# A change to a kernel

A Trainium2 kernel in raw Bass. Each change is traced through the code before it is run; then its result is given, and at the end why.

## The inputs

From the reference program:

~~~python
kernel_name = 'mk_decoder_preln_d1_seqx_r4_8a4c88'
~~~

The reference program's inputs, by name, type and shape:

~~~text
x: float32 [4, 1024, 256]
ctx_1024: float32 [4, 154, 256]
L0_attn_W_in: float32 [256, 1024]
L0_attn_conv_w: float32 [512, 4]
L0_attn_conv_b: float32 [512]
L0_attn_W_x: float32 [512, 32]
L0_attn_W_dt: float32 [512, 512]
L0_attn_b_dt: float32 [512]
L0_attn_A_log: float32 [512, 16]
L0_attn_D: float32 [512]
L0_attn_W_out: float32 [512, 256]
L0_xattn_hW: float32 [256, 256]
L0_xattn_hb: float32 [256]
L0_xattn_cW: float32 [256, 256]
L0_xattn_cb: float32 [256]
L0_xattn_qW: float32 [256, 256]
L0_xattn_qb: float32 [256]
L0_xattn_kW: float32 [256, 256]
L0_xattn_kb: float32 [256]
L0_xattn_vW: float32 [256, 256]
L0_xattn_vb: float32 [256]
L0_xattn_oW: float32 [256, 256]
L0_xattn_ob: float32 [256]
L0_ffn_norm_weight: float32 [256]
L0_ffn_gate_weight: bfloat16 [8, 256]
L0_ffn_gate_bias: bfloat16 [8]
L0_ffn_mlp1_weight: bfloat16 [8, 512, 256]
L0_ffn_mlp1_bias: bfloat16 [8, 512]
L0_ffn_mlp2_weight: bfloat16 [8, 256, 256]
L0_ffn_mlp2_bias: bfloat16 [8, 256]
~~~

## The kernel

This version passes the check below. Parts that the changes do not touch are left out, as marked.

~~~python
from collections import namedtuple
from contextlib import ExitStack
import concourse.bass as bass
from concourse import mybir
F32 = mybir.dt.float32
BF16 = mybir.dt.bfloat16
U32 = mybir.dt.uint32
ACT = mybir.ActivationFunctionType
ALU = mybir.AluOpType
AX_X = mybir.AxisListType.X
P = 128
HALF = 512
# ... lines 13 to 16 left out
def decoder_layer(nc, t, out):
    B, S, D = t["x"].shape
    DI = t["W_dt"].shape[0]
    N = t["A_log"].shape[1]
# ... lines 21 to 23 left out
    I = t["mlp2_wT"].shape[1]
    LK = t["ctxT"].shape[1] // B
    DK, CT, TT = D // P, DI // P, S // P
    NH = S // HALF
    TH = TT // NH
    KEYS = LK // 2
    ALLK = B * LK
    assert NH == 2 and DK == 2 and I == 2 * P and LK % 2 == 0 and KEYS <= P and E * NH == N
# ... lines 32 to 34 left out
    vod = nc.dram_tensor("vo_rows", (B * KEYS, 2 * D), F32, kind="Internal").ap()
# ... lines 36 to 42 left out
    with ExitStack() as ctx:
        def sb(name, shape, dt=F32):
            return ctx.enter_context(nc.sbuf_tensor(name, shape, dt))
        def sem(name):
            return ctx.enter_context(nc.semaphore(name))
        w_in = sb("w_in", [P, DK, 2 * DI])
        w_dt = sb("w_dt", [P, CT, DI])
        w_out = sb("w_out", [P, CT, D])
        w_x = sb("w_x", [P, CT, 2 * N])
        conv_w = sb("conv_w_sb", [P, CT, KTAPS])
        chan = sb("chan", [P, 3, CT])
        a_neg = sb("a_neg", [P, CT * N])
        w1 = sb("w1", [P, E * DK * 2 * I], BF16)
        w2 = sb("w2", [P, E * 2 * D])
        bias1 = sb("bias1", [P, E * 4])
        bias2 = sb("bias2", [64, D])
        gate_w = sb("gate_w", [P, DK, E], BF16)
# ... lines 60 to 70 stand in the diff
        shift = sb("shift", [P, 4 + CT])
        cap_bias = shift[:, 4:4 + CT]
        xt = sb("xt", [P, TT, D])
        xnT = sb("xnT", [P, DK, S])
        nfT = sb("nfT", [P, DK, S], BF16)
        xc = sb("xc", [P, CT, S])
        dt = sb("dt", [P, CT, S])
        dtu = sb("dtu", [P, CT, S])
        b_bc = sb("b_bc", [P, NH, HALF])
        c_tok = sb("c_tok", [P, TT, N])
        stage = sb("stage", [P, TT, DI])
        xn_a = stage[:, :, D:2 * D]
        xn_c = stage[:, :, 0:D]
# ... lines 84 to 103 left out
        evicted = work[:, 9216:10240].rearrange("p (e t) -> p e t", e=2)
# ... lines 105 to 159 left out
        assert o[0] <= CTX_AT
        cT = work[:, CTX_AT:CTX_AT + DK * ALLK].rearrange("p (k f) -> p k f", k=DK)
        kT = [work[:, CTX_AT + DK * ALLK:CTX_AT + (DK + 1) * ALLK], wbc[:, :, :].rearrange("p a t -> p (a t)")[:, 0:ALLK]]
        assert 6912 + TH * D <= CTX_AT + DK * ALLK and CTX_AT + (DK + 1) * ALLK <= 8704
        z_kept_in = [work[:, 8704:8704 + CT * P].rearrange("p (d t) -> p d t", d=CT),
                     mix[:, :].bitcast(F32).rearrange("p (d t) -> p d t", d=CT)]
        vT = kT
        flat_res = res[:, :, :].rearrange("p a d -> p (a d)")
        flat_kq = kq[:, :, :].rearrange("p k f -> p (k f)")
        ctxT = [[mix[:, 0:2 * (ALLK // 2)].bitcast(F32), flat_kq],
                [wbc[:, :, :].rearrange("p a t -> p (a t)")[:, 640:640 + ALLK // 2],
                 w_qo[:, :, :].rearrange("p k d -> p (k d)")[:, 0:ALLK // 2]]]
# ... lines 172 to 178 stand in the diff
        ps = ctx.enter_context(nc.psum_tensor("ps", [P, 8, HALF], F32))
# ... lines 180 to 186 stand in the diff
            else:
                bank = HT_BANKS + (d % 2) * 2 if alone else HT_BANKS
            return ps[:, bank:bank + 2, :].rearrange("p a t -> p (a t)")
        w_first = sem("w_first")
        w_early = sem("w_early")
        w_fold = sem("w_fold")
        w_late = sem("w_late")
        passed = sem("passed")
        consts = sem("consts")
        shift_set = sem("shift_set")
        act_scaled = sem("act_scaled")
        dve_scaled = sem("dve_scaled")
# ... lines 199 to 236 left out
        hT_used = sem("hT_used")
        evict_ready = sem("evict_ready")
        evict_added = sem("evict_added")
# ... lines 240 to 301 left out
            tail += tiles_of("N", c) + [("G", 0, c), ("CT", 0, c)]
# ... lines 303 to 327 left out
        class Phase:
# ... lines 329 to 345 left out
            def bank(self, job):
                return ps[:, self.banks[self.jobs.index(job)], :]
# ... lines 348 to 370 left out
        def wait_apart(eng, sem, value):
            eng.wait_ge(sem, value)
            eng.sem_inc(passed, 1)
# ... lines 374 to 380 left out
        KCH = ALLK // 2
# ... lines 382 to 403 left out
        def state(b, hf, it, par):
            return b * N + hf * (N // 2) + it * 2 + par
        def down_banks(b):
            return (6, 2) if b is None else (6, 6)
        ITS = N // 4
        DBU_CREDIT, SCAN_CREDIT, HT_CREDIT, HT_READY_CREDIT = 8, 4, HT_BANKS, 16
# ... lines 410 to 412 left out
        Added = namedtuple("Added", "gate_product linear_product accumulate finalize skip gated_product scan")
# ... lines 414 to 453 left out
        def _(sp):
# ... lines 455 to 487 left out
                    sp.dma_start(ctxT[k][c], t["ctxT"][k * P:(k + 1) * P, c * KCH:(c + 1) * KCH]).then_inc(w_fold, 16)
            for i, name in enumerate(("qb", "cb", "kb", "vb")):
                sp.dma_start(fbias[:, i, :], t[name].rearrange("(k p) -> p k", p=P),
                              allow_slow_non_contiguous=True).then_inc(w_fold, 16)
            sp.dma_start(ob_row, t["ob"].rearrange("(a f) -> a f", a=1)).then_inc(w_fold, 16)
            def load_b(b, hf, it, par):
                wait_apart(sp, dbu_ready, state(b, hf, it, par) * CT + CT)
                sp.dma_start(b_bcs[par].rearrange("p (o t) -> p o t", o=1),
                             bd[bass.ds(state(b, hf, it, par), 1), :].partition_broadcast(P)
                             ).then_inc(b_loaded[par], 16)
            def phases(ph):
                r, b, n = ph.c_row, ph.a_row, ph.n_row
# ... lines 500 to 505 stand in the diff
                def store_left(i):
                    ph.wait_taken(sp, ("ZL", i, 0))
                    sp.dma_start(zd[b % 2][:, :, Z_LEFT[i] * HALF:Z_LEFT[i] * HALF + P],
                                 evicted[:, i, :].rearrange("p (d t) -> p d t", d=CT)).then_inc(open_stored, 16)
                if r is not None and n is not None:
                    ph.wait_mm(sp, ("Y", CT - 1, NH - 1))
                    sp.sem_inc(passed, 1)
                    load_x(n, xn_a, x_next_in)
                if r is None:
                    ph.wait_taken(sp, z_head[CT - 1])
                    sp.dma_start(zd[0][:, :, 0:HALF], soft[:, 0:CT, :]).then_inc(z_head_stored, 16)
                    ph.wait_taken(sp, z_head[CT])
# ... lines 518 to 545 left out
                if r is not None:
                    done, cols = (NH - 1, slice(0, S)) if b is not None else (0, slice(0, HALF))
                    ph.wait_taken(sp, ("CT", 0, done))
                    sp.dma_start(combd[bass.ds(r * E, E), cols], rows[32:32 + E, cols]).then_inc(comb_stored, 16)
                    wait_apart(sp, comb_stored, r * 16 + 16)
            def loop(b, bp):
# ... lines 552 to 567 left out
                def store_early(n):
                    first, _, end = folds_of(n)
                    for i in range(first, end):
# ... lines 571 to 575 left out
                        if what == "ZL":
                            src = (z_kept_in[0].rearrange("p d t -> p (d t)") if buf == 0 else evicted[:, a - 2, :])
# ... lines 578 to 622 left out
                if bp is None:
# ... lines 624 to 633 left out
                    for i in range(2):
                        sp.dma_start(vod[i * 2 * KEYS:(i + 1) * 2 * KEYS, :].rearrange("(b p) f -> p b f", p=KEYS),
# ... lines 636 to 657 left out
            sp.wait_ge(out_stored, B * 2 * 16 + STORE_CREDIT)
        @block.gpsimd
        def _(pool):
            pool.sem_inc(dbu_ready, DBU_CREDIT)
            pool.sem_inc(aw_ready, EX_CREDIT)
            pool.sem_inc(evict_added, EVICTED)
            for i, value in enumerate((-LIMIT, ALPHA / 2 * LIMIT, 2 * LIMIT, STEP_CAP)):
                pool.memset(shift[:, i:i + 1], value).then_inc(shift_set, 1)
            pool.memset(ident[:, :], 0.0).then_inc(consts, 1)
            pool.memset(ones, 1.0).then_inc(consts, 1)
            pool.memset(minus_half[:, :], -0.5).then_inc(consts, 1)
            pool.iota(iota[:, 0, :], [[1, E]], base=0, channel_multiplier=0,
                      allow_small_or_imprecise_dtypes=True).then_inc(consts, 1)
            pool.wait_ge(consts, 1)
# ... lines 672 to 678 stand in the diff
                pool.wait_ge(ve_ready[n], row * NH + c + 1)
                pool.tensor_tensor((rstd_next if apart else rstd)[:, tiles], (ve_next if apart else ve)[:, tiles],
                                   minus_half[:, tiles], ALU.pow).then_inc(rstd_ready[n], 1)
            def step_input(ph, i):
                _, d, c = steps[i]
                cols = slice(c * HALF, (c + 1) * HALF)
                ph.wait_taken(pool, steps[i])
                pool.tensor_tensor(dtu[:, d, cols], dt[:, d, cols], xc[:, d, cols], ALU.mult).then_inc(dtu_ready[0], 1)
            def first_product(b, d):
                pool.wait_ge(dtu_ready[0], b * POOL_STEPS + d * NH + NH)
                state_product(b * N, 0, d)
            def last_product(b, c):
# ... lines 691 to 750 left out
                add_first()
                state_product(b * N + 1, 1, 2)
                state_product(b * N + 1, 1, 3)
                weigh_first()
            def state_product(w, par, d):
                pool.wait_ge(hT_ready, (w - 1) * TT + HT_READY_CREDIT)
                pool.tensor_tensor(slot(par, d), dtu[:, d, :], b_bcs[par], ALU.mult).then_inc(dbu_ready, 1)
            def loop(b, bp, run=True):
                def weigh(hf, it, par):
                    ex_a = gated_a[1 - par]
                    pool.wait_ge(wbc_loaded[1 - par], (bp * 2 * ITS + hf * ITS + it) * 16 + 16 * par)
                    pool.wait_ge(both_a, state(bp, hf, it, par) * 2 + HALF_CREDIT)
# ... lines 763 to 774 stand in the diff
                        return
                    w = state(b, hf, it, par)
                    pool.wait_ge(b_loaded[par], (b * 2 * ITS + hf * ITS + it) * 16 + 16)
                    for d in range(CT):
                        state_product(w, par, d)
                    add_evicted(hf, it, par)
                    if bp is not None:
                        weigh(hf, it, par)
                def gate(c):
                    ph, cols = phase_after(b), slice(c * HALF, (c + 1) * HALF)
                    for d in range(CT // 2):
                        ph.wait_taken(pool, ("Y", d, c))
                        wait_apart(pool, gate_ready, b * CT * NH + c * CT + d + 1)
# ... lines 788 to 801 left out
        def _(act):
# ... lines 803 to 805 left out
            def scale_weights():
# ... lines 807 to 809 left out
                act.activation(a_neg[:, :], a_neg[:, :], ACT.Copy, scale=-1.0).then_inc(act_scaled, 1)
            def keep_folded(first, last_one):
                act.wait_ge(w_fold, (FOLD_LOADS + 1) * 16)
                for i in range(first, last_one):
                    what, k, c = early_jobs[i]
                    bank = ps[:, FOLD_BANKS[i % 2], :]
# ... lines 816 to 821 left out
                    if what == "ZL":
                        last = act.activation(z_kept_in[0].rearrange("p d t -> p (d t)") if k == 1 else evicted[:, k - 2, :],
                                              bank, ACT.Copy)
                    elif what == "TN":
                        last = act.activation(xnT[:, k, c * HALF:(c + 1) * HALF], bank, ACT.Copy)
                    elif what in ("PX", "PZ"):
                        last = act.activation(z_kept_in[buf], bank.rearrange("p (d t) -> p d t", d=CT), ACT.Copy)
                    elif what == "WQH":
                        act.activation(wqh[:, k, :], bank[:, 0:D], ACT.Copy)
# ... lines 831 to 835 left out
                    elif what == "KQ":
                        for i in range(B // 2):
                            last = act.activation(kq_all[c * (B // 2) + i][:, k * LK:(k + 1) * LK],
                                                  bank[:, i * LK:(i + 1) * LK], ACT.Copy)
                    elif what == "KROW":
                        last = act.activation(k_row[:, keys], bank[0:1, 0:KCH], ACT.Copy)
                    elif what == "WQO":
                        last = act.activation(w_qo[:, k, :], bank[:, 0:D], ACT.Copy)
                    elif what == "OROW":
                        last = act.activation(o_row[0:1, :], bank[0:1, 0:D], ACT.Copy)
                    else:
                        last = act.activation(vo_all[k // 4][:, k % 4 * D:(k % 4 + 1) * D], bank[0:KEYS, 0:D], ACT.Copy)
                    last.then_inc(fold_kept, 1)
            def phases(ph):
                r, b, n_row = ph.c_row, ph.a_row, ph.n_row
                def conv_in(d):
                    for c in halves:
                        ph.wait_mm(act, ("X", d, c))
                        act.activation(dtu[:, d, c * HALF:(c + 1) * HALF], ph.bank(("X", d, c)), ACT.Copy
# ... lines 855 to 871 left out
                def keep_z_head(jobs):
                    for i, job in jobs:
                        ph.wait_mm(act, job)
                        act.activation(soft[:, i, :], ph.bank(job), ACT.Copy).then_inc(act_freed, 1)
# ... lines 876 to 884 left out
                    ph.wait_mm(act, steps[i])
                    act.activation(soft[:, i, :], ph.bank(steps[i]), ACT.Relu, scale=-1.0, bias=cap_bias[:, d:d + 1]
                                   ).then_inc(cap_ready, 1)
                    act.wait_ge(cap_ready, b * CT * NH + i + 1)
                    act.activation(soft[:, i, :], soft[:, i, :], ACT.Exp, scale=-1.0, bias=shift[:, 3:4]
                                   ).then_inc(soft_exp, 1)
                    act.wait_ge(soft_exp, b * CT * NH + i + 1)
                    act.activation(soft[:, i, :], soft[:, i, :], ACT.Ln, bias=1.0).then_inc(soft_ready, 1)
                def opening_decay(d):
                    ph.wait_taken(act, steps[d * NH + NH - 1])
                    decay(b, r is None, 0, 0, 0, d, opening=r is not None)
                def keep_rows(c):
                    ph.wait_mm(act, ("CT", 0, c))
# ... lines 898 to 904 stand in the diff
                    _, k, c = job
                    ph.wait_mm(act, job)
                    act.activation(dst[:, k, c * HALF:(c + 1) * HALF], ph.bank(job), ACT.Copy).then_inc(act_freed, 1)
                def keep_probs(k, c):
                    job = ("PT", k, c)
                    ph.wait_mm(act, job)
                    act.activation(probsT[0:KEYS, k, c * HALF:(c + 1) * HALF], ph.bank(job)[0:KEYS, :],
                                   ACT.Copy).then_inc(act_freed, 1)
                def keep_bc():
                    ph.wait_mm(act, ("B", 0, 0))
                    act.activation(bc_sb, ph.bank(("B", 0, 0))[:, 0:QUARTER], ACT.Copy).then_inc(act_freed, 1)
                def sum_squares(c):
                    for a in range(c * TH, (c + 1) * TH):
# ... lines 918 to 923 left out
                def experts_in(c):
                    act.wait_ge(w_late, 7 * 16)
                    for job in tiles_of("N", c):
                        ph.wait_mm(act, job)
                        act.activation(nfT[:, job[1], c * HALF:(c + 1) * HALF], ph.bank(job), ACT.Copy,
                                       scale=norm_w[:, job[1]:job[1] + 1]).then_inc(act_freed, 1)
                def keep_normed(kind, dst, c):
                    for job in tiles_of(kind, c):
                        ph.wait_mm(act, job)
                        act.activation(dst[:, job[1], c * HALF:(c + 1) * HALF], ph.bank(job), ACT.Copy
# ... lines 934 to 985 left out
                else:
                    old, new = loop(r, r - 1 if r > 0 else None, False), loop(b, r, False)
                    if r > 0:
                        old.late_linear(1, ITS, 0)
                        old.clip(state(r - 1, 1, ITS, 0) * 2)
                    old.evict(1, ITS, 0)
                    act.preload_act_table(ACT.Silu)
                    for c in halves:
                        old.gate_silus(c, range(CT))
# ... lines 995 to 1095 left out
                act.activation(decay_in(d, alone, opening), dt[:, d, :], ACT.Exp,
                               scale=a_neg[:, bass.ds(it * 2 + (d * N + hf * (N // 2) + par), 1)]
                               ).then_inc(exp_ready, 1)
            def loop(b, bp, run=True):
                if bp is not None and run:
                    act.wait_ge(shift_set, 3)
                    act.wait_ge(dve_scaled, 3)
                nxt = b is not None and bp is not None and b + 1 < B
                def evict(hf, it, par):
                    w = state(b, hf, it, par) - 1
                    n = it * 2 + (hf * (N // 2) + par - 1)
                    if hf == 0 and isinstance(it, int) and it == 0:
                        if b == 0:
# ... lines 1109 to 1118 stand in the diff
                    bank = ps[:, GATE_BANK, :]
                    def relu():
                        wait_apart(act, p1_ready, s * 4 + (j * 2 + 1))
                        act.activation(bank, bank, ACT.Relu, scale=-1.0,
                                       bias=bias1[:, bass.ds(it * 8 + (par * 4 + j), 1)]).then_inc(both_gate, 1)
                    def tanh_neg():
                        wait_apart(act, both_gate, s * 2 + (j + 1))
                        act.activation(gate_t[:, j, :], bank, ACT.Tanh, scale=-ALPHA / 2, bias=shift[:, 1:2]
                                       ).then_inc(both_tanh, 1)
                        wait_apart(act, both_tanh, s * 2 + (j + 1))
                        act.activation(bank, bank, ACT.Identity, bias=shift[:, 0:1]).then_inc(both_neg, 1)
                    return relu, tanh_neg
                def keep_z(hf, it, par):
                    n = z_job(b, hf, it, par)
                    wait_apart(act, z_stored, n * 16 + Z_CREDIT)
                    wait_apart(act, z_ready, n + 1)
                    act.activation(z_kept_in[1], ps[:, 0, :].rearrange("p (d t) -> p d t", d=CT), ACT.Copy
                                   ).then_inc(z_kept, 1)
                def gate_silus(c, tiles):
                    wait_apart(act, z_loaded[c], b * 16 + 16)
                    for d in tiles:
                        act.activation(dt[:, d, c * HALF:(c + 1) * HALF], soft[:, c * CT + d, :], ACT.Silu
                                       ).then_inc(gate_ready, 1)
# ... lines 1142 to 1148 stand in the diff
                    bank = ps[:, LINEAR_BANK, :]
                    turning = isinstance(it, int) and it * 2 + par == 0
                    col = 4 * E - 1 if turning else it * 8 + (par * 4 - 1)
                    wait_apart(act, p1_ready, state(bp, hf, it, par) * 4)
                    act.activation(bank, bank, ACT.Relu, scale=-1.0, bias=bias1[:, bass.ds(col, 1)]
                                   ).then_inc(both_linear, 1)
                def linear_in(hf, it, par, j):
                    bank = ps[:, LINEAR_BANK, :]
                    wait_apart(act, p1_ready, state(bp, hf, it, par) * 4 + (j * 2 + 2))
                    act.activation(bank, bank, ACT.Relu, scale=-1.0,
                                   bias=bias1[:, bass.ds(it * 8 + (par * 4 + 2 + j), 1)]).then_inc(both_linear, 1)
                def clip(n):
                    bank = ps[:, LINEAR_BANK, :]
# ... lines 1162 to 1203 left out
                def expert_only(hf, it, par, begin=True, end=True):
# ... lines 1205 to 1208 left out
                    for j in range(0 if begin else 1, 2 if end else 1):
# ... lines 1210 to 1212 left out
                        act.activation(ex_g[:, j, :], ps[:, GATE_BANK, :], ACT.Relu, scale=-1.0,
# ... lines 1214 to 1217 left out
                        act.activation(ex_l[:, j, :], ps[:, LINEAR_BANK, :], ACT.Relu, scale=-1.0,
# ... lines 1219 to 1228 left out
                if b is None:
                    ph = phase_between(B)
                    for hf in halves:
# ... lines 1232 to 1234 left out
                        act.activation(rows[32:32 + E, hf * HALF:(hf + 1) * HALF], ph.bank(("CT", 0, hf))[0:E, :], ACT.Copy
                                       ).then_inc(act_freed, 1)
                        if hf == 1:
                            ph.wait_taken(act, ("CT", 0, 1))
                            act.dma_start(combd[bass.ds(bp * E, E), HALF:S], rows[32:32 + E, HALF:S]
                                          ).then_inc(comb_stored, 16)
                        expert_only(hf, 0, 0, begin=hf == 1)
                        if hf == 0:
                            for job in tiles_of("N", 1):
                                ph.wait_mm(act, job)
                                act.activation(nfT[:, job[1], HALF:S], ph.bank(job), ACT.Copy,
# ... lines 1246 to 1280 left out
        def _(dve):
# ... lines 1282 to 1287 left out
            dve.sem_inc(hT_used, HT_CREDIT)
# ... lines 1289 to 1322 left out
            def phases(ph):
# ... lines 1324 to 1456 left out
                    add_tile("V", 7)
                    expert_input(0)
                    ph.wait_taken(dve, ("V", TT - 1, 0))
                    norm_stats(ph, 2, xt, 1)
                    route_scores(ph, 0)
                    norm_apply(ph, 2, xt, xc16, x16_ready, 1)
                    route_ranks(ph, 0)
                    route_weights(ph, 0)
                    mean_square(1)
                    expert_input(1)
                else:
                    old, new = loop(r, r - 1 if r > 0 else None, False), loop(b, r, False)
# ... lines 1469 to 1475 stand in the diff
                    old.accumulate(1, ITS, 0, 5)
                    old.skip(ph, 0, (1, 2))
                    old.accumulate(1, ITS, 0, 6)
                    old.accumulate(1, ITS, 0, 7)
                    old.skip(ph, 0, (3,))
                    old.gated_product(ph, 0)
                    old.skip(ph, 1, range(CT))
                    old.gated_product(ph, 1)
                    dve.wait_ge(xt_loaded, r * 32 + 32)
                    add_tile("O", 0)
                    add_tile("O", 1)
                    add_tile("O", 2)
# ... lines 1488 to 1503 left out
                    if r > 0:
                        old.finalize(1, 0)
                        old.finalize(1, 1)
# ... lines 1507 to 1532 left out
                    if r > 0:
                        old.finalize(1, 2)
# ... lines 1535 to 1538 left out
                    if r > 0:
                        old.finalize(1, 3)
                        old.finalize(1, 4)
# ... lines 1542 to 1575 left out
                    new.accumulate(0, 0, 1, 2)
                    new.accumulate(0, 0, 1, 3)
                    new.scan(1)
                    new.gate_product(s, 1)
                    new.accumulate(0, 0, 1, 4)
                    new.accumulate(0, 0, 1, 5)
# ... lines 1582 to 1584 left out
                    new.accumulate(0, 0, 1, 6)
                    new.accumulate(0, 0, 1, 7)
# ... lines 1587 to 1638 left out
            def loop(b, bp, run=True):
                def accumulate(hf, it, par, a):
                    w = state(b, hf, it, par) - 1
                    n = it * 2 + (hf * (N // 2) + par - 1)
                    dve.wait_ge(hT_ready, w * TT + (a + 1 + HT_READY_CREDIT))
                    if hf == 0 and isinstance(it, int) and it == 0:
                        dve.tensor_scalar(stage[:, a, :], ps[:, a % HT_BANKS, :], c_tok[:, a, n:n + 1], None, ALU.mult
                                          ).then_inc(hT_used, 1)
                        return
                    dve.scalar_tensor_tensor(stage[:, a, :], ps[:, a % HT_BANKS, :], c_tok[:, a, bass.ds(n, 1)],
                                             stage[:, a, :], ALU.mult, ALU.add).then_inc(hT_used, 1)
                def finalize(hf, part):
# ... lines 1651 to 1654 left out
                    if part == 0:
# ... lines 1656 to 1660 left out
                        dve.tensor_copy(mix[:, first_half], ps[:, bank, :])
                    elif part == 1:
                        dve.tensor_copy(mix[:, last_half], ps[:, bank + 1, :]).then_inc(mix_taken, 1)
# ... lines 1664 to 1673 left out
                def add_banked(half):
                    cols = slice(half * HALF, (half + 1) * HALF)
                    if half == 0:
                        dve.wait_ge(mix_added, bp * 2 + 1)
                    wait_apart(dve, res_banked, bp * 2 + half + 1)
                    ins = dve.scalar_tensor_tensor(res[:, :, :].rearrange("p a d -> p (a d)")[:, cols], ps[:, half, :], 1.0,
                                                   mix[:, cols], ALU.mult, ALU.add)
                    ins.then_inc(out_ready if half else res_summed, 1)
# ... lines 1682 to 1695 left out
                def gate_product(s, j):
                    wait_apart(dve, both_neg, s * 2 + j + 1)
                    dve.scalar_tensor_tensor(gate_t[:, j, :], gate_t[:, j, :], 1.0, ps[:, GATE_BANK, :],
                                             ALU.add, ALU.mult).then_inc(both_u, 1)
                def linear_product(s, par, j):
                    wait_apart(dve, both_clipped, s * 2 + j + 1)
                    wait_apart(dve, both_u, s * 2 + j + 1 + HALF_CREDIT)
                    if j == 0:
                        wait_apart(dve, p2_ready, s - 1 + EX_CREDIT)
                    dve.scalar_tensor_tensor(gated_a[par][:, j, :], ps[:, LINEAR_BANK, :], 1.0 - LIMIT,
                                             gate_t[:, j, :], ALU.add, ALU.mult).then_inc(both_a, 1)
                def body(hf, it, par, first):
                    second = hf == 1 and isinstance(it, int) and par == 1
                    w = state(b, hf, it, par)
                    if bp is not None:
                        s = state(bp, hf, it, par)
# ... lines 1712 to 1723 stand in the diff
                        if second:
                            finalize(0, 0)
                            finalize(0, 1)
                    scan(w, par, 2, decay_in(2, bp is None))
                    accumulate(hf, it, par, 6)
                    if bp is not None:
                        linear_product(s, par, 0)
                        if second:
                            finalize(0, 2)
                    scan(w, par, 3, decay_in(3, bp is None))
                    accumulate(hf, it, par, 7)
                    if bp is not None:
# ... lines 1736 to 1771 left out
                if not run:
                    return Added(gate_product, linear_product, accumulate, finalize, skip, gated_product,
# ... lines 1774 to 1778 left out
                if b == B - 1:
                    ph = phase_after(b)
                    linear_product(state(bp, 1, ITS, 0) - 1, 1, 1)
                    for a in range(EVICTED, 6):
                        accumulate(1, ITS, 0, a)
                    skip(ph, 0, range(CT))
                    for a in range(6, TT):
                        accumulate(1, ITS, 0, a)
# ... lines 1787 to 1796 left out
        def _(pe):
            pe.sem_inc(p2_ready, EX_CREDIT)
            pe.sem_inc(hT_ready, HT_READY_CREDIT)
            def fold(first, last_one):
# ... lines 1801 to 1803 left out
                for i in range(first, last_one):
                    what, k, c = early_jobs[i]
                    bank = ps[:, FOLD_BANKS[i % 2], :]
                    if what in ("ZL", "TN", "PX", "PZ"):
# ... lines 1808 to 1813 left out
                        elif what == "TN":
                            pe.wait_ge(xn_a_ready, TT + (c + 1) * TH)
                            for a in range(TH):
                                mm = pe.transpose(bank[:, a * P:(a + 1) * P], xn_c[:, c * TH + a, k * P:(k + 1) * P],
                                                  ident[:, :])
# ... lines 1819 to 1830 left out
                    pairs = {"WQH": lambda: [(qwT[:, q, cols], hwb[:, q, :]) for q in range(DK)],
# ... lines 1832 to 1837 left out
                             "OROW": lambda: [(bq[:, q, :], owT[:, q, :]) for q in range(DK)] + [(ones[0:1, 0:1], ob_row)],
                             "VO": lambda: [(vT[q][:, k * KEYS:(k + 1) * KEYS], owT[:, q, :]) for q in range(DK)]
                                   + [(ones[0:1, 0:KEYS], o_row[0:1, :])]}[what]()
# ... lines 1841 to 1854 left out
            def transposes(ph, job, src, idn):
                _, k, c = job
                ph.wait_bank(pe, job)
                for a in range(TH):
                    mm = pe.transpose(ph.bank(job)[:, a * P:(a + 1) * P], src[:, c * TH + a, k * P:(k + 1) * P],
                                      idn[:, :])
                mm.then_inc(mm_ready, 1)
            def do(ph, *job):
                run = {"ZL": job_zl, "Z": job_z, "TN": job_tn, "O": job_o, "T": job_t, "X": job_x, "T2": job_t2, "Q": job_q,
                       "PT": job_pt, "V": job_v, "B": job_b, "C": job_c, "S": job_s, "N": job_n, "G": job_g, "CT": job_ct}
                run[job[0]](ph, ph.c_row, ph.a_row, job)
            def do_all(ph, jobs):
                for job in jobs:
# ... lines 1868 to 1874 stand in the diff
                        continue
                    if job == ("T2", 0, 1):
                        query_out(ph, 0)
                        query_out(ph, 1)
                    if job == ("PT", 0, 0):
                        query_out(ph, 2)
                        query_out(ph, 3)
                    if job[0] == "V" and job[1] >= TH:
                        query_out(ph, job[1])
                    do(ph, *job)
            def between(ph):
                r, b, n_row = ph.c_row, ph.a_row, ph.n_row
                experts = r - 1 if r > 0 else None
                old, new = loop(r, experts, False), loop(b, r, False)
                old.last_transposes((0, 1))
                old.last_transposes((2, 3))
                if r > 0:
                    old.late_down(1, ITS, 0)
                job_y(ph, r, ("Y", 0, 0), experts)
                old.last_transposes((4, 5))
                for d in (1, 2, 3):
                    job_y(ph, r, ("Y", d, 0), experts)
                old.last_transposes((6, 7))
# ... lines 1898 to 1903 left out
                if r > 0:
                    old.last_down()
# ... lines 1906 to 1930 left out
                do_all(ph, tiles_of("N", 0))
                do_all(ph, tiles_of("N", 1))
# ... lines 1933 to 1954 left out
                new.up(0, 0, 0, 1, 1)
                new.first_transposes((4, 5))
                ph.wait_taken(pe, ("CT", 0, NH - 1))
                new.bias(0)
                new.up(0, 0, 1, 0, 0)
                new.first_transposes((6, 7))
                new.up(0, 0, 1, 0, 1)
                new.up(0, 0, 1, 1, 0)
                if n_row is not None:
                    new.z_product(0, 0, 1)
                new.down(0, 0, 1, (0,))
                new.up(0, 0, 1, 1, 1)
# ... lines 1967 to 1975 stand in the diff
                transposes(ph, job, stage, ident)
            def job_o(ph, r, b, job):
                a = job[1]
                ph.wait_bank(pe, job)
                if a == 2 and r == B - 1:
                    pe.wait_ge(mix_taken, r * 2 + 1)
                pe.wait_ge(w_out_loaded, r * 16 + 16)
                for count in gated:
                    pe.wait_ge(count, r * CT + (a // TH + 1) * (CT // 2))
                product(ph.bank(job)[:, 0:D], [(dt[:, d, a * P:(a + 1) * P], w_out[:, d, :])
                                               for d in range(CT)]).then_inc(mm_ready, 1)
            def job_t(ph, r, b, job):
                pe.wait_ge(xn_a_ready, b * TT + (job[2] + 1) * TH)
                transposes(ph, job, xn_a, ident)
# ... lines 1990 to 2002 left out
            def job_tn(ph, r, b, job):
                pe.wait_ge(xn_a_ready, ph.n_row * TT + (job[2] + 1) * TH)
                transposes(ph, job, xn_a, ident)
# ... lines 2006 to 2009 left out
            def job_t2(ph, r, b, job):
                pe.wait_ge(xn_c_ready, r * TT + (job[2] + 1) * TH)
                transposes(ph, job, xn_c, ident)
# ... lines 2013 to 2019 left out
            def job_pt(ph, r, b, job):
# ... lines 2021 to 2023 left out
                for a in range(TH):
                    mm = pe.transpose(ph.bank(job)[0:KEYS, a * P:(a + 1) * P],
                                      probs[:, c * TH + a, k * KEYS:(k + 1) * KEYS], ident[:, :])
# ... lines 2027 to 2032 left out
            def job_v(ph, r, b, job):
# ... lines 2034 to 2037 left out
                for k in range(2):
                    mm = pe.matmul(dst, probsT[0:KEYS, k, tok], vo[:, k, :], start=False, stop=(k == 1))
# ... lines 2040 to 2050 left out
            def job_c(ph, r, b, job):
# ... lines 2052 to 2054 left out
                for u in range(2):
                    mm = pe.transpose(ph.bank(job)[:, u * P:(u + 1) * P], bc_sb[:, u * P:(u + 1) * P], ident[:, :])
# ... lines 2057 to 2062 left out
            def job_n(ph, r, b, job):
                c = job[2]
                pe.wait_ge(nf_ready, r * TT + (c + 1) * TH)
                transposes(ph, job, xn_c, ident)
# ... lines 2067 to 2074 left out
            def job_ct(ph, r, b, job):
# ... lines 2076 to 2081 left out
                for a in range(TH):
                    mm = pe.transpose(ph.bank(job)[0:E, a * P:(a + 1) * P], comb[:, c * TH + a, :], ident[:, :])
                mm.then_inc(mm_ready, 1)
            def up_product(hf, it, par, j, g):
                wcol = (it * 2 + par) * (DK * 2 * I) + (j * P + g * I)
                for k in range(DK):
                    mm = pe.matmul(ps[:, GATE_BANK + g, :], w1[:, bass.ds(wcol + k * 2 * I, P)],
                                   nfT[:, k, hf * HALF:(hf + 1) * HALF], start=(k == 0), stop=(k == DK - 1))
                mm.then_inc(p1_ready, 1)
            def up_products(hf, it, par, j):
                n = state(0, hf, it, par) * 2 + j
                pe.wait_ge(g_ready, n + 1)
                up_product(hf, it, par, j, 0)
                pe.wait_ge(l_ready, n + 1)
                up_product(hf, it, par, j, 1)
            def loop(b, bp, run=True):
                if bp is not None and run:
                    pe.wait_ge(dve_scaled, 3)
                down_at = down_banks(b)
# ... lines 2101 to 2110 stand in the diff
                        mm.then_inc(hT_ready, 1)
                def bias_product(hf):
                    if b is not None or hf == 0:
                        pe.wait_ge(mix_taken, bp * 2 + hf + 1)
                    if b is None:
                        phase_between(B).wait_taken(pe, ("CT", 0, hf))
                    for a in range(TH):
                        tok = slice((hf * TH + a) * P, (hf * TH + a + 1) * P)
                        pe.matmul(ps[:, down_at[hf] + a // 2, (a % 2) * D:(a % 2 + 1) * D], rows[32:32 + E, tok],
                                  bias2[32:32 + E, :], start=(a % 2 == 0), stop=True, skip_group_check=True)
                def down_products(s, par, col, tiles, hf):
                    ex_a = ex_sets[par][3] if b is None else gated_a[par]
                    for j in tiles:
                        if j == 0:
                            pe.wait_ge(aw_ready, s + 1 + EX_CREDIT)
                        for a in range(TH):
                            mm = pe.matmul(ps[:, down_at[hf] + a // 2, (a % 2) * D:(a % 2 + 1) * D],
# ... lines 2128 to 2134 left out
                    if not isinstance(it, int) or par >= lag:
                        down_products(s - lag, (par - lag) % 2, it * (4 * D) + (par - lag) * 2 * D, tiles, hf)
                    elif hf == 1:
                        down_products(s - lag, (par - lag) % 2, (E + par - lag) * 2 * D, tiles, 0)
                def up(hf, it, par, j, g):
                    taken = both_a if g else both_u
                    pe.wait_ge(taken, state(bp, hf, it, par) * 2 + (j + HALF_CREDIT))
                    up_product(hf, it, par, j, g)
                def late_down(hf, it, par):
                    s = state(bp, hf, it, par) - 2
                    if not (isinstance(it, int) and it == 0):
                        down_products(s, par, it * (4 * D) + (par - 2) * 2 * D, (1,), hf)
                    elif hf == 1:
# ... lines 2148 to 2154 stand in the diff
                    def transposes_of(tiles):
                        transpose_states(state(b, hf, it, par) - 1, 1 - par, tiles)
                    if hf == 0 and first:
                        fold(folds_of(n)[0], folds_of(n)[2])
                        return
                    if nxt and not (hf == 0 and isinstance(it, int)):
                        if hf == 1 and isinstance(it, int):
                            pe.wait_ge(z_kept, z_job(b, 1, 0, par))
                        else:
                            pe.wait_ge(z_kept, z_job(b, hf, it, par))
                    if bp is not None and hf == 1 and not isinstance(it, int) and par == 0:
                        pe.wait_ge(res_summed, bp + 1)
                        transposes_of((0,))
# ... lines 2168 to 2199 left out
                        do_all(phase_between(B), tiles_of("N", 1))
# ... lines 2201 to 2240 left out
    E, I2, D = v[ffn + "mlp1_weight"].shape
# ... lines 2242 to 2264 left out
~~~

## The check

Each version is built for the chip and then run in the instruction-level simulator with its race detector on. The run must end, and the outputs must be finite and agree with the reference within bounds. A version can fail by a data race, a semaphore race, a deadlock, NaN or inf, wrong values, a read of memory that it has not written, or a refusal by the build. The simulator fills memory that was never written with NaN and refuses most reads of bytes that still belong to an earlier tile. The race detector takes semaphore waits and drains, with what follows from them, as order. Queue order serves between TensorE's matmuls and transposes, except in the row-tile case below; on another engine it does not order a compute instruction's write after an earlier compute instruction's read, whatever the distance. It also counts as data races, when nothing orders them, two engines on one PSUM bank and 32-partition quadrant, reads included; two matmuls from different row tiles of one tiling mode into one bank and quadrant; and two Pool instructions in which different Q7 cores both read or both write the same 16 partitions, the cores being counted from each operand's start partition. A wait on an engine's compute instruction covers its earlier compute instructions. Most reads of SBUF or PSUM bytes last written under another tensor's name are refused, padding included.

## Change 1, to the kernel above

~~~diff
--- before.py
+++ after.py
@@ -60,11 +60,11 @@
         gate_b = sb("gate_b", [P, 1, E], BF16)
         norm_w = sb("norm_w", [P, DK])
         kq = sb("kq", [P, DK, LK])
-        vo = sb("vo", [KEYS, 2, D])
+        vo_all_rows = sb("vo", [P, 2, D])
+        vo = vo_all_rows[0:KEYS, :, :]
         w_qo = sb("w_qo", [P, DK, D])
         rows = sb("rows", [64, S])
         ident = sb("ident", [P, P])
-        ident16 = sb("ident16", [P, P], BF16)
         ones = bias2[0:1, 0:P]
         minus_half = sb("minus_half", [P, TT])
         iota = sb("iota", [P, 1, E])
@@ -172,7 +172,8 @@
         kq_all = [flat_res[:, i * DK * LK:(i + 1) * DK * LK] for i in range(B - 1)] + [flat_kq]
         vo_all = [nfT[:, :, :].rearrange("p k s -> p (k s)").bitcast(F32)[0:KEYS, :], work[0:KEYS, 6912:6912 + TH * D]]
         k_row = rows[0:1, 0:ALLK]
-        o_row, ob_row = (vo[0:1, i, :] for i in range(2))
+        o_row = rows[0:1, ALLK:ALLK + D]
+        ob_row = sb("ob_row", [1, D])[:, :]
         bias1_raw = wbc[:, 0, 0:E * 2].bitcast(BF16)
         bias2_raw = wbc[:, 1, 0:D // 2].bitcast(BF16)
         w2_raw = dt[:, :, :].rearrange("p a d -> p (a d)")[:, 0:E * D].bitcast(BF16)
@@ -180,7 +181,15 @@
         HT_BANKS = 2
         GATE_BANK, LINEAR_BANK = 4, 5
         EVICTED = 2
-        SUMMED = TT - EVICTED
+        MORE = 1
+        def evicts(b):
+            return EVICTED + (MORE if b == 0 else 0)
+        def evicted_before(b, w):
+            return w * (EVICTED + MORE) if b == 0 else w * EVICTED + N * MORE
+        def used_before(b, w):
+            return w * (TT - EVICTED - MORE) if b == 0 else w * (TT - EVICTED) - N * MORE
+        def evicted_to(e):
+            return evicted[:, e, :] if e < EVICTED else vo_all_rows[:, :, :].rearrange("p k d -> p (k d)")
         def decay_in(d, alone, opening=False):
             if opening:
                 bank = (4, 4, 6, 0)[d]
@@ -500,6 +509,8 @@
                 if r is not None:
                     sp.dma_start(kq[:, :, :], kqd[bass.ds(r * P, P), :].rearrange("p (k f) -> p k f", k=DK)
                                  ).then_inc(kv_loaded, 16)
+                    if r == 0:
+                        sp.wait_ge(evict_added, evicted_before(0, N) + EVICTED)
                     sp.dma_start(vo[:, :, :], vod[bass.ds(r * KEYS, KEYS), :].rearrange("p (k f) -> p k f", k=2)
                                  ).then_inc(kv_loaded, 16)
                 left = b is not None and b > 1
@@ -672,7 +683,6 @@
             pool.affine_select(out=ident[:, :], in_=ident[:, :], compare_op=ALU.not_equal, fill=1.0, base=0,
                                pattern=[[-1, P]], channel_multiplier=1).then_inc(consts, 1)
             pool.wait_ge(consts, 5)
-            pool.tensor_copy(ident16[:, :], ident[:, :]).then_inc(consts, 1)
             def norm_scale(n, row, c):
                 tiles = slice(c * TH, (c + 1) * TH)
                 apart = n == 0 and row > 1
@@ -763,12 +773,12 @@
                     pool.tensor_tensor(ex_a, ex_a, wbc[:, 1 - par:2 - par, :].broadcast_to([P, 2, HALF]),
                                        ALU.mult).then_inc(aw_ready, 1)
                 def add_evicted(hf, it, par):
-                    for e in range(EVICTED):
-                        pool.wait_ge(evict_ready, (state(b, hf, it, par) - 1) * EVICTED + e + 1)
+                    for e in range(evicts(b)):
+                        pool.wait_ge(evict_ready, evicted_before(b, state(b, hf, it, par) - 1) + e + 1)
                         if hf == 0 and isinstance(it, int) and it == 0:
-                            pool.tensor_copy(stage[:, e, :], evicted[:, e, :]).then_inc(evict_added, 1)
+                            pool.tensor_copy(stage[:, e, :], evicted_to(e)).then_inc(evict_added, 1)
                         else:
-                            pool.tensor_tensor(stage[:, e, :], stage[:, e, :], evicted[:, e, :],
+                            pool.tensor_tensor(stage[:, e, :], stage[:, e, :], evicted_to(e),
                                                ALU.add).then_inc(evict_added, 1)
                 def body(hf, it, par, first):
                     if hf == 0 and first:
@@ -898,7 +908,7 @@
                     act.activation(rows[32:32 + E, c * HALF:(c + 1) * HALF], ph.bank(("CT", 0, c))[0:E, :],
                                    ACT.Copy).then_inc(act_freed, 1)
                 def keep_left(i):
-                    act.wait_ge(evict_added, b * N * EVICTED + EVICTED)
+                    act.wait_ge(evict_added, evicted_before(b, b * N) + EVICTED)
                     ph.wait_mm(act, ("ZL", i, 0))
                     act.activation(evicted[:, i, :], ph.bank(("ZL", i, 0)), ACT.Copy).then_inc(act_freed, 1)
                 def keep_tile(job, dst):
@@ -1109,10 +1119,10 @@
                             act.wait_ge(fold_z_stored[2], 32)
                         elif b > 1:
                             act.wait_ge(open_stored, (b - 1) * 32)
-                    wait_apart(act, evict_added, w * EVICTED + EVICTED)
-                    for e in range(EVICTED):
+                    wait_apart(act, evict_added, evicted_before(b, w) + EVICTED)
+                    for e in range(evicts(b)):
                         wait_apart(act, hT_ready, w * TT + (e + 1 + HT_READY_CREDIT))
-                        act.activation(evicted[:, e, :], ps[:, e % HT_BANKS, :], ACT.Copy,
+                        act.activation(evicted_to(e), ps[:, e % HT_BANKS, :], ACT.Copy,
                                        scale=c_tok[:, e, bass.ds(n, 1)]).then_inc(evict_ready, 1)
                 def gate_chain(hf, it, par, j):
                     s = state(bp, hf, it, par)
@@ -1142,7 +1152,7 @@
                 def bank_res(half):
                     if half == 0:
                         wait_apart(act, res_loaded, bp * 32 + 16)
-                    wait_apart(act, hT_used, state(b, 1, 0, 1) * SUMMED - 1 + half + HT_CREDIT)
+                    wait_apart(act, hT_used, used_before(b, state(b, 1, 0, 1)) - 1 + half + HT_CREDIT)
                     act.activation(ps[:, half, :], res[:, half * 2:half * 2 + 2, :].rearrange("p a d -> p (a d)"), ACT.Copy
                                    ).then_inc(res_banked, 1)
                 def late_linear(hf, it, par):
@@ -1469,7 +1479,8 @@
                     s = state(r, 0, 0, 0)
                     if r > 0:
                         old.linear_product(state(r - 1, 1, ITS, 0) - 1, 1, 1)
-                    old.accumulate(1, ITS, 0, 2)
+                    if r > 0:
+                        old.accumulate(1, ITS, 0, 2)
                     old.accumulate(1, ITS, 0, 3)
                     old.skip(ph, 0, (0,))
                     old.accumulate(1, ITS, 0, 4)
@@ -1712,12 +1723,16 @@
                     if hf == 0 and first:
                         return
                     scan(w, par, 0, decay_in(0, bp is None))
-                    accumulate(hf, it, par, 2)
+                    if bp is not None:
+                        accumulate(hf, it, par, 2)
                     accumulate(hf, it, par, 3)
+                    if bp is None:
+                        accumulate(hf, it, par, 4)
                     if bp is not None:
                         linear_product(s - 1, 1 - par, 1)
                     scan(w, par, 1, decay_in(1, bp is None))
-                    accumulate(hf, it, par, 4)
+                    if bp is not None:
+                        accumulate(hf, it, par, 4)
                     accumulate(hf, it, par, 5)
                     if bp is not None:
                         gate_product(s, 0)
@@ -1868,7 +1883,7 @@
                     do(ph, *job)
             def phases(ph):
                 if ph.c_row is None:
-                    pe.wait_ge(consts, 6)
+                    pe.wait_ge(consts, 5)
                 later = tiles_of("N", 1) + [("G", 0, 1), ("CT", 0, 1)] if ph.a_row is None else []
                 for job in ph.jobs:
                     if job[0] == "Y" or job in later:
@@ -1967,9 +1982,9 @@
             def job_y(ph, r, job, experts):
                 _, d, c = job
                 if d == 0:
-                    pe.wait_ge(hT_used, (r + 1) * (N * SUMMED) - (TT - TH if c == 0 else 0) + HT_CREDIT)
+                    pe.wait_ge(hT_used, used_before(r, (r + 1) * N) - (TT - TH if c == 0 else 0) + HT_CREDIT)
                 if c == 0 and d == 0:
-                    pe.wait_ge(evict_added, r * (N * EVICTED) + (N * EVICTED + EVICTED))
+                    pe.wait_ge(evict_added, evicted_before(r, (r + 1) * N) + EVICTED)
                 if c == 0 and d == (2 if r == B - 1 else 0) and experts is not None:
                     pe.wait_ge(both_u, state(experts, 1, ITS, 0) * 2 + HALF_CREDIT)
                     pe.wait_ge(both_a, state(experts, 1, ITS, 0) * 2 + HALF_CREDIT)
@@ -2101,10 +2116,10 @@
                 def transpose_states(w, par, tiles):
                     pe.wait_ge(scan_done, w * CT + CT + SCAN_CREDIT)
                     for a in tiles:
-                        if EVICTED <= a < 2 * EVICTED:
-                            pe.wait_ge(evict_ready, w * EVICTED + (a - EVICTED + 1))
+                        if HT_BANKS <= a < evicts(b) + HT_BANKS:
+                            pe.wait_ge(evict_ready, evicted_before(b, w) + (a - HT_BANKS + 1))
                         else:
-                            pe.wait_ge(hT_used, w * SUMMED + (a + 1 if a < EVICTED else a - EVICTED + 1))
+                            pe.wait_ge(hT_used, used_before(b, w) + (a + 1 if a < HT_BANKS else a - evicts(b) + 1))
                         for d in range(CT):
                             mm = pe.transpose(ps[:, a % HT_BANKS, d * P:(d + 1) * P],
                                               slot(par, d)[:, a * P:(a + 1) * P], ident[:, :])
@@ -2148,7 +2163,7 @@
                         down_products(s, par, (E + par - 2) * 2 * D, (1,), 0)
                 nxt = b is not None and bp is not None and b + 1 < B
                 def z_product(hf, it, par):
-                    pe.wait_ge(hT_used, state(b, hf, it, par) * SUMMED + 1)
+                    pe.wait_ge(hT_used, used_before(b, state(b, hf, it, par)) + 1)
                     input_product(ps[:, 0, :], for_gate(hf, it, par), bass.ds(it * P + hf * HALF, P)).then_inc(z_ready, 1)
                 def body(hf, it, par, first):
                     n = state(0, hf, it, par)
~~~

### Trace

1. Hunks in order.
- SBUF names: `vo` becomes the first KEYS rows of a 128-row tensor, still named "vo". `ident16` goes.
- `o_row` moves to `rows[0:1, ALLK:ALLK + D]`; `ob_row` gets its own [1, D] tensor.
- `SUMMED` goes; `evicts`, `evicted_before`, `used_before` and `evicted_to` appear. Row 0 evicts three tiles, the third into "vo".
- SP: a wait on `evict_added` before the `vo` load of row 0.
- Pool: the `ident16` copy and its `consts` increment go; `add_evicted` loops over `evicts(b)`.
- ACT: `keep_left`, `evict` and `bank_res` take new counts.
- DVE: row 0 drops tile 2; tile 4 comes before scan 1 when `bp is None`.
- PE: `consts` 6 becomes 5; new counts in `job_y`, `transpose_states` and `z_product`.

2. Do the new counts join at the row boundary? For row 0, `evicted_before` is 3w, reaching 3N at w = N. For later rows it is 2w + N, which is also 3N at w = N. `used_before` is 5w and then 6w - N; both give 5N at w = N. The totals agree with 3 + 5 = 8 and 2 + 6 = 8 tiles per state. The formulas join.

3. Bank reuse in row 0: tile a uses bank `a % 2`, so it must follow the reader of tile a - 2. Tiles 2, 3 and 4 satisfy `HT_BANKS <= a < 5` and wait for `evict_ready` 3w + 1, 3w + 2 and 3w + 3, the evictions of tiles 0, 1 and 2. Tile 5 waits for `hT_used` 5w + 5 - 3 + 1 = 5w + 3. With `HT_CREDIT` 2, as implied by `HT_BANKS = 2` and the old waits, that is the first DVE read, tile 3. Tile 7 needs 5w + 5, the read of tile 5. Tile 0 of the next state needs 5w' + 1, which is tile 6 of the state before; tile 1 needs 5w' + 2, which is tile 7. Each wait names the right reader, so no bank is overwritten early or accessed by two engines through this path.

4. The same test for row 1: `evicts` is 2, tiles 2 and 3 wait on evictions, and tile 4 waits for 6w - N + 3, the first DVE read. The first state w = N asks tile 0 for 5N + 1, met by row 0's tile 6. This holds across the boundary.

5. Is DVE's count in step with its own tiles? In the loop body, `bp is not None` guards tile 2, and `bp is None` belongs to row 0's first loop. Row 0 then reads 3, 4, 5, 6, 7: five increments. In the phase after it, `if r > 0:` guards tile 2 and tiles 3 to 7 follow, five again. The order is ascending, so every count has one meaning.

6. The third buffer: can ACT overwrite `vo` before Pool has read it? `evict` waits for `evict_added` at `evicted_before(b, w) + EVICTED`. The start credit is 2, so for w = 1 it asks 3 + 2 = 5, all three adds of state 0. Pool waits `evict_ready` 3w + e + 1 before each read. Shape: "vo" flattened is 2 * D = 512 columns for D = 256, equal to a stage tile of 512. All 128 partitions are allocated, and ACT writes them before Pool reads them. Closed.

7. `vo` then receives row 0's attention rows. SP waits `evicted_before(0, N) + EVICTED` = 3N + 2, which is every row 0 add plus credit. The DMA write thus follows Pool's last read and, through `evict_ready`, ACT's last write. PE's value products run under the unchanged `kv_loaded` path. The writer and the name are both "vo". Ordered.

8. Can that SP wait hang? The final add needs `old.evict(1, ITS, 0)`, which for r = 0 comes before ACT's `gate_silus` and needs PE's tiles 0 to 2. PE issues `last_transposes((0, 1))` and `((2, 3))` before any Y job. No printed line there needs SP work queued after the wait, and Y itself already needs those adds. Pool's own order there is left out. No cycle is shown.

9. `job_y` for r = 0: with c = 0 it wants 5N - 4 + 2 = 5N - 2. After DVE's tile 3 of the last state the count is 5(N - 1) + 1 + 2 = 5N - 2. Exact. Stage tiles 0 to 2 are covered by `evict_added` 3N + 2. With c = 1 the value is 5N + 2, all reads.

10. Is stage tile 2 now written too early by Pool, given that stage also holds `xn_a` and `xn_c`? Its first write is a `tensor_copy` after `evict_ready`, which follows `hT_ready`, an increment after PE's preceding transposes out of stage. Tiles 0 and 1 take the same chain. DVE no longer touches tile 2 in row 0, so no two engines accumulate it. Closed.

11. Could the third eviction or the earlier tile 4 close a cycle within row 0's loop? ACT's third eviction waits for PE's tile 2, which needs only the first eviction. DVE's tile 4 waits for that third eviction, and only then runs scan 1. Row 0's fold jobs also sit on PE and ACT. Their positions among tiles 1 to 4, and of `evict` among the decays, are left out. The old order already needed evictions 0 and 1 before scan 1, so the `evict` call stood before any decay that waits on scan 1. A fold placed between the tiles could still block; no printed line does it.

12. Moved rows: `k_row` covers ALLK columns of row 0 of `rows`, and `o_row` begins just after. The printed `wbc` slice 640 + ALLK/2 must fit in 1024, so ALLK is at most 768 and ALLK + D at most 1024 = S. They are disjoint and in bounds. Printed writes of `rows` for the router use partitions 32 and up. `o_row` is written by the "OROW" keep before "VO" reads it. `ob_row` is loaded by its DMA under `w_fold`. Both start at partition 0, as `ones` does, so the one-row products are legal.

13. `consts`: three memsets, iota and affine_select give 5, and Pool and PE wait for 5. The identity is complete at 5. Printed transposes use `ident`. Left-out uses of `ident16` or a wait for 6 cannot be seen.

14. Remaining counts: `bank_res` and `z_product` run for b > 0, where 6w - N matches the actual total. `keep_left` at b asks 2bN + N + 2, every earlier add. Space: +1024 bytes for `ob_row` and -256 for `ident16`, a small growth; the total is not formable.

15. No printed access is left unordered. The riskiest new access is ACT's writes to "vo" against the row 0 load, closed by SP's wait at 3N + 2. The remaining doubt is a hang in the unseen interleave of folds and transposes. The forecast is a pass.

Verdict before the run: it passes the check (chance of passing: 77 in 100).

### Result

The version passed the check.

## Why change 1 passed

A near version failed with a data race:

~~~text
RaceCondition: Single-core race (core 0)
READ(minus_half) without proper synchronization with prior op WRITE(minus_half) which is Pool instruction #11, but this READ is only synchronized with Pool instructions through #9.
Prior Instruction I-1140 :  PL Memset out=[dt.float32@minus_half_set:[[8, 128], [1, 8]]] mode=Const constant=3204448256  update:S[consts]++1
Current Instruction I-1147 :  PL TensorTensor wait:S[ve_ready0]>=1 out=[dt.float32@rstd_set:[[8, 128], [1, 4]]] in=[dt.float32@ve_set:[[8, 128], [1, 4]], dt.float32@minus_half_set:[[8, 128], [1, 4]]] op=AluOpType.pow  update:S[rstd_ready0]++1
~~~

From that version to this one:

~~~diff
--- before.py
+++ after.py
@@ -683,4 +683,5 @@
             pool.affine_select(out=ident[:, :], in_=ident[:, :], compare_op=ALU.not_equal, fill=1.0, base=0,
                                pattern=[[-1, P]], channel_multiplier=1).then_inc(consts, 1)
+            pool.wait_ge(consts, 5)
             def norm_scale(n, row, c):
                 tiles = slice(c * TH, (c + 1) * TH)
~~~

Two of the places that could have broken are the third eviction buffer and the deleted copy. "vo" holds row 0's third tile, and `sp.wait_ge(evict_added, evicted_before(0, N) + EVICTED)` asks 3N + 2 (credit 2), all 3N adds, before the load overwrites it.

The near version shows the other place. The `ident16` copy goes, but `pool.wait_ge(consts, 5)`, which stood before it, must stay. Five Pool instructions raise `consts`: three memsets (`ident`, `ones`, `minus_half`), the iota and the `affine_select`. `norm_scale` reads `minus_half` in its `pow`, waiting only on `ve_ready`.

Without the wait at 5, the earlier `pool.wait_ge(consts, 1)` covers, of these five, the `ident` memset alone, likely the message's #9. The `minus_half` memset is #11, so I-1147 reads what I-1140 wrote without order. Here the wait at 5 covers all five.

The deciding rule comes from the message: a Pool read needs a wait or an explicit drain that covers the earlier Pool write of the same bytes, queue order notwithstanding. The skill's GPSIMD page warns only of partitions written by a different core. I-1140 and I-1147 both cover 128 partitions, so each core reads what it wrote itself; harm on a chip is not run.

The trace in hindsight. The forecast was right. Steps 6 and 7 decided the main risk: state 1's eviction asks 3 + 2 = 5, and the load asks 3N + 2; both recount. Step 13 found the kept wait at 5 but tied it only to the identity; that it also orders `minus_half` before the `pow` was not noted. Steps 8, 11 and 13 rested on left-out lines: Pool's order, the place of folds among tiles, and other uses of `ident16`. The pass settles for the checker that no hang or stale name arises there.

To carry over. When an instruction is deleted after a semaphore wait on Pool, list every later Pool read which that wait also orders, not only the deleted one's operand, and check the wait's value still counts their writers.
